# A change to a kernel

A Trainium2 kernel in raw Bass. Each change is traced through the code before it is run; then its result is given, and at the end why.

## The inputs

From the reference program:

~~~python
kernel_name = 'mk_seq_preln_d1_jaxref_r4_3ef11b'
_drawn_inputs = setup_inputs
def setup_inputs(seed: int=0):
    np.random.seed(seed)
    _w = jnp.asarray
    def _L0_attn_setup():
        import jax, jax.numpy as jnp
        import numpy as np
        HIDDEN = 1024
        NUM_HEADS = 32
        HEAD_DIM = HIDDEN // NUM_HEADS
        B, S = (2, 256)
        def _alibi_slopes(n):
            start = 2.0 ** (-2.0 ** (-(np.log2(n) - 3)))
            return np.array([start ** (i + 1) for i in range(n)], dtype=np.float32)
        key = jax.random.key(seed)
        k1, k2, k3, k4 = jax.random.split(key, 4)
        hidden_states = jax.random.normal(k1, (B, S, HIDDEN), jnp.float32)
        Wq = jax.random.normal(k2, (HIDDEN, HIDDEN), jnp.float32) * 0.02
        Wkv = jax.random.normal(k3, (HIDDEN, 2 * HEAD_DIM), jnp.float32) * 0.02
        Wo = jax.random.normal(k4, (HIDDEN, HIDDEN), jnp.float32) * 0.02
        return {'hidden_states': hidden_states, 'Wq': Wq, 'Wkv': Wkv, 'Wo': Wo}
    _L0_attn_in = _L0_attn_setup()
    def _L0_ffn_setup():
        import jax, jax.numpy as jnp
        import numpy as np
        IN_FEATURES = 1024
        def _dequantize(qweight, scale, zero_point):
            N, K_packed = qweight.shape
            groups = K_packed // 3
            p = qweight.reshape(N, groups, 3)
            v0 = p[:, :, 0] & 63
            v1 = p[:, :, 0] >> 6 & 63
            v2 = p[:, :, 1] & 63
            v3 = p[:, :, 2] & 63
            unpacked = jnp.stack([v0, v1, v2, v3], axis=2).reshape(N, groups * 4)
            unpacked = unpacked[:, :IN_FEATURES]
            return (unpacked.astype(jnp.float32) - zero_point) * scale
        key = jax.random.key(seed)
        k1, k2, k3, k4, k5 = jax.random.split(key, 5)
        x = jax.random.normal(k1, (8, 512, 1024), dtype=jnp.float32)
        qweight = jax.random.randint(k2, (1024, 768), 0, 1024, dtype=jnp.int32)
        weight_scale = jax.random.uniform(k3, (1024, 1), dtype=jnp.float32) * 0.02 + 0.001
        weight_zero_point = jax.random.uniform(k4, (1024, 1), dtype=jnp.float32) * 63.0
        bias = jax.random.normal(k5, (1024,), dtype=jnp.float32)
        return {'x': x, 'qweight': qweight, 'weight_scale': weight_scale, 'weight_zero_point': weight_zero_point, 'bias': bias}
    _L0_ffn_in = _L0_ffn_setup()
    _d = {'L0_attn_hidden_states': _L0_attn_in['hidden_states'], 'L0_attn_Wq': _L0_attn_in['Wq'], 'L0_attn_Wkv': _L0_attn_in['Wkv'], 'L0_attn_Wo': _L0_attn_in['Wo'], 'L0_ffn_qweight': _L0_ffn_in['qweight'], 'L0_ffn_weight_scale': _L0_ffn_in['weight_scale'], 'L0_ffn_weight_zero_point': _L0_ffn_in['weight_zero_point'], 'L0_ffn_bias': _L0_ffn_in['bias']}
    _x0 = _d['L0_attn_hidden_states']
    _d['L0_attn_hidden_states'] = jax.random.normal(jax.random.fold_in(jax.random.key(seed), 1), (4, 512, 1024), dtype=_x0.dtype)
    del _x0
    return _d
def setup_inputs(seed=0):
    import zlib
    import numpy as np
    out = dict(_drawn_inputs(seed))
    spreads = {}
    factors = {}
    for name, (base, spread) in spreads.items():
        noise = np.random.default_rng([zlib.crc32(name.encode()), seed]).standard_normal(out[name].shape)
        drawn = base * np.exp(spread * noise) if base else spread * noise
        out[name] = jnp.asarray(drawn.astype(out[name].dtype))
    for name, factor in factors.items():
        out[name] = (out[name] * factor).astype(out[name].dtype)
    return out
~~~

## The kernel

This version passes the check below. Parts that the changes do not touch are left out, as marked.

~~~python
from contextlib import ExitStack
import concourse.bass as bass
import numpy as np
from concourse import mybir
ALU = mybir.AluOpType
ACT = mybir.ActivationFunctionType
F32 = mybir.dt.float32
F32R = mybir.dt.float32r
BF16 = mybir.dt.bfloat16
I32 = mybir.dt.int32
P = 128
B, S, D = 4, 512, 1024
HEADS, HD = 32, 32
ROWS = B * S
CK = D // P
TPB = S // P
# ... lines 17 to 41 left out
def layer(nc, x, x_t, wq, wkv, wo, qweight_t, rows, kpos, slopes, out_t, qh_d, ql_d, ext_d, wi_d, inv_d, o_d, st_d):
    ctx = ExitStack()
    with ctx:
# ... lines 45 to 51 left out
        ident, share = sb("ident", [P, P]), sb("share", [P, P])
# ... lines 53 to 65 left out
        with ExitStack() as stage:
# ... lines 67 to 70 left out
            wkv2 = sb("wkv2", [P, CK, P], F32R)
            kv = sb("kv", [64, S])
            raw_kv = sb("raw_kv", [P, CK, 64])
            xs = sb("xs", [P, CK, S])
# ... lines 75 to 81 left out
            mean_b, rstd_b = sb("mean_b", [P, S]), sb("rstd_b", [P, 2, S])
            kt = sb("kt", [P, S])
            qt = sb("qt", [P, 2, S])
# ... lines 85 to 119 left out
        p_st = ctx.enter_context(nc.psum_tensor("p_st", [P, 3, S], F32))
# ... lines 121 to 125 left out
        p_mean = p_st[:, 2, :]
# ... lines 127 to 129 left out
        xs_in = [sem(f"xs_in{c}") for c in range(CK)]
# ... lines 131 to 135 left out
        kv_in, kv_hi, kv_lo, kv_low, kv_sum = (sem(n) for n in ("kv_in", "kv_hi", "kv_lo", "kv_low", "kv_sum"))
        wq_hi, wq_lo = sem("wq_hi"), sem("wq_lo")
        ln_stats, ln_aggr, ln_std, ln_rstd = (sem(n) for n in ("ln_stats", "ln_aggr", "ln_std", "ln_rstd"))
        st_out, mean_in, mean_done = sem("st_out"), sem("mean_in"), sem("mean_done")
        neg_mean, sq_done, st_turned, st_taken = (sem(n) for n in ("neg_mean", "sq_done", "st_turned", "st_taken"))
        rstd_in = sem("rstd_in")
        x_mid, x_hi, x_lo = sem("x_mid"), sem("x_hi"), sem("x_lo")
# ... lines 143 to 159 left out
        wi_in, wi_freed = [sem(f"wi_in{m}") for m in range(CK)], sem("wi_freed")
        x2_in = [[sem(f"x2_in{i}{h}") for h in range(2)] for i in range(2)]
        o_in = [sem(f"o_in{i}") for i in range(4)]
        inv_in = [sem(f"inv_in{i}") for i in range(2)]
        inv_1_in = [sem(f"inv_1_in{i}") for i in range(6)]
        o_norm, o_hi, o_lo = (sem(n) for n in ("o_norm", "o_hi", "o_lo"))
        tile_done, evicted = sem("tile_done"), sem("evicted")
        acc_done, pr_hi, pr_lo, summed = (sem(n) for n in ("acc_done", "pr_hi", "pr_lo", "summed"))
        centred, y_hi, y_lo, squared, sq_added = (sem(n) for n in ("centred", "y_hi", "y_lo", "squared", "sq_added"))
        ys_raw, dev_done, rstd_done, ysn_done = (sem(n) for n in ("ys_raw", "dev_done", "rstd_done", "ysn_done"))
        offset_done, pre_done, res_done = sem("offset_done"), sem("pre_done"), sem("res_done")
        stored = [[sem(f"stored{i}{h}") for h in range(2)] for i in range(2)]
        LASTB = B - 1
        BY_ACT = (6, 7, 4, 5) + tuple(range(2 * TPB, TILES))
        IN_ORDER = tuple(range(TPB)) + BY_ACT
        APART = {6: qi[:, :].bitcast(F32), 7: qw[:, :].bitcast(F32)}
# ... lines 176 to 190 stand in the diff
        MEAN, YSUM, SQUARES = range(3)
        SPILL_AT = (0, P, 3 * P, 6 * P)
        BANK, BANK_AT = (0, 0, 1, 2), (0, P, 0, 0)
        BANK_LAST = (1, 1, 2, 3)
        def xt(b, low):
            return (xt0 if b % 2 == 0 else xt1)[:, CK * low:CK * low + CK, :]
        def x_tile(T):
            return APART[T] if T in APART else xin[:, T % 3, :]
        def x_landed(T):
            if T in APART:
                return x_apart[T % 2], 16
            return x_in[T % 3], 16 * sum(i % 3 == T % 3 and i not in APART for i in range(T + 1))
        def bank(n):
            return n % 5 if n <= CK * LASTB else (n - CK * LASTB - 1) % 2
        def bank_before(n):
            return max((i for i in range(n) if bank(i) == bank(n)), default=-1)
# ... lines 207 to 219 left out
        def tile_at(kind, t, m):
            return CK * PHASES.index((kind, t)) + m
        def o_part(k, low):
            return (o_b if k // CK == 1 else o_a)[:, k % CK, low, :]
        def y_part(t, m, low):
            return o_a[:, m, low, :] if t == B - 1 else (yl if low else yh)[:, m, :]
# ... lines 226 to 249 left out
        def _(sp):
# ... lines 251 to 254 left out
            def load_x(T):
                before = max((i for i in range(T) if i % 3 == T % 3 and i not in APART), default=-1)
                if T not in APART and before in BY_ACT:
                    sp.wait_ge(sq_done, BY_ACT.index(before) + 1)
# ... lines 259 to 261 left out
            def load_xs(b, c):
                at_least(sp, x_lo, CK * (b - 1) + c + 1)
                sp.dma_start(xs[:, c, :], xt_v[:, c, b * S:(b + 1) * S]).then_inc(xs_in[c], 16)
# ... lines 265 to 267 left out
            def spread_stats(b):
                sp.wait_ge(st_out, 16 * (b + 1))
                if b > 0:
                    sp.wait_ge(mean_done, 1)
                    at_least(sp, x_mid, CK * b if b > 1 else 0)
                    sp.dma_start(mean_b[:, :], st_d[b:b + 1, 0:S].to_broadcast([P, S])).then_inc(mean_in, 16)
                at_least(sp, q_freed, CK * (b - 1))
                at_least(sp, kt_done, 4 * (b - 1))
                sp.dma_start(rstd_b[:, b % 2, :], st_d[b:b + 1, S:2 * S].to_broadcast([P, S])).then_inc(rstd_in, 16)
            def load_codes(e):
                if e % 4 != 1:
                    at_least(sp, unpacked, e)
                    sp.wait_ge(sq_done, BY_ACT.index(7) + 1)
                    sp.dma_start(qw[:, :], qw_v[e // 4, max(e % 4 - 1, 0)]).then_inc(qw_in, 16)
            def project(b):
                more = b < LASTB
                if more:
# ... lines 285 to 293 left out
                for m in range(CK):
                    if not more and m in (6, 7):
                        store_max(m - 6)
                    if not more and m in (2, 4, 6):
# ... lines 298 to 304 left out
                    if more and m == TURN_M[b] - 1:
                        store_stats(b + 1)
                    if more and m == TURN_M[b]:
# ... lines 308 to 400 left out
                if own_place(k) is not None:
                    sp.wait_ge(st_done, NU * (STEPS - 1 if own_place(k) < 4 else STEPS))
                elif 2 * CK <= k < 2 * CK + 2:
                    sp.wait_ge(o_lo, k - 3)
                else:
                    at_least(sp, o_norm, k - 5 if CK <= k < 2 * CK else k - 1)
                src = inv_d[b].rearrange("(j r) q -> j r q", j=4)[:, g:g + 1, :].to_broadcast([4, 32, S])
                sp.dma_start(inv_at(k), src).then_inc(inv_landed(k)[0], 16)
            def load_wi(m):
                if m < CK - 1:
                    sp.wait_ge(wi_freed, m + 1)
                else:
                    sp.wait_ge(tile_done, tile_at("o", 1, CK - 1) + 1)
                sp.dma_start(wi[:, m, :, :].bitcast(F32), wi_d[m]).then_inc(wi_in[m], 16)
            def store(t, m):
                sp.wait_ge(res_done, CK * t + m + 1)
# ... lines 417 to 422 stand in the diff
                load_x(T)
            for u in range(CK, 2 * CK):
                load_wq(u)
            for T in (6, 7, 3, 4, 5):
                load_x(T)
            for c in range(5):
                load_xs(1, c)
            store_stats(0)
            load_xs(1, 5)
            spread_stats(0)
            load_xs(1, 6)
            load_xs(1, 7)
            sp.dma_start(ext_d, slopes.rearrange("r h s -> r (h s)")).then_inc(ext_out, 16)
            for b in range(B):
                project(b)
            for s in range(STEPS):
# ... lines 439 to 494 left out
        def _(pool):
# ... lines 496 to 511 left out
            def o_normal(k):
                pool.wait_ge(o_in[k % 4], 16 * (k // 4) + 16)
                pool.wait_ge(*inv_landed(k))
                pool.tensor_tensor(ob[:, k % 4, :], ob[:, k % 4, :], inv_at(k), ALU.mult).then_inc(o_norm, 1)
            def o_low(k):
                pool.wait_ge(o_hi, k + 1)
                pool.tensor_tensor(o_part(k, 1), ob[:, k % 4, :], o_part(k, 0), ALU.subtract).then_inc(o_lo, 1)
# ... lines 519 to 537 left out
            def y_low(m):
                k = CK * LASTB + m
                pool.wait_ge(y_hi, k + 1)
                pool.tensor_tensor(y_part(LASTB, m, 1), xc_at(LASTB, m), y_part(LASTB, m, 0), ALU.subtract).then_inc(y_lo, 1)
            def add_offset(t, m):
                pool.wait_ge(offset_done, m + 1)
                pool.tensor_tensor(x2_part(t, m), x2_part(t, m), xc[:, m % 3, :], ALU.add).then_inc(pre_done, 1)
            pool.memset(ident[:, :], 0.0).then_inc(consts, 1)
            pool.memset(share[:, :], 1.0 / D).then_inc(consts, 1)
            pool.memset(pick[:, :], 1.0).then_inc(consts, 1)
            pool.memset(mask[:, :], ABOVE).then_inc(consts, 1)
            pool.memset(eps[:, :], EPS).then_inc(consts, 1)
            pool.wait_ge(consts, 5)
            pool.affine_select(out=ident[:, :], in_=ident[:, :], compare_op=ALU.not_equal, fill=1.0, base=0,
                               pattern=[[-1, P]], channel_multiplier=1).then_inc(consts, 1)
            own = mask[:, S - P:S]
            pool.affine_select(out=own, in_=own, compare_op=ALU.is_ge, fill=LOWEST, base=0,
                               pattern=[[-1, P]], channel_multiplier=1).then_inc(consts, 1)
            for at in (0, 8):
                pool.memset(pick[:, at:at + 7], 0.0).then_inc(consts, 1)
# ... lines 558 to 563 stand in the diff
                add(s, 0)
                cut(s, 2)
                cut(s, 3)
                add(s, 1)
            for m in range(1, CK):
                add_x2(0, m)
            for t in (1, 2, 3):
                for m in range(CK):
                    if m > 0:
                        add_x2(t, m)
                    for i in (2 * m, 2 * m + 1):
                        if 0 < i < CK:
                            add_square(t - 1, i)
                    if t == 1 and m > 4:
                        o_normal(2 * CK + m - 5)
                        o_low(2 * CK + m - 5)
                    if t == 2 and m > 3:
                        o_normal(3 * CK + m - 4)
                if t == 1:
                    for k in range(2 * CK + 3, 3 * CK):
                        o_normal(k)
                        o_low(k)
                if t == 2:
                    for k in range(3 * CK, 3 * CK + 4):
                        o_low(k)
                    for k in range(3 * CK + 4, 4 * CK):
                        o_normal(k)
                        o_low(k)
            for m in range(CK):
                y_low(m)
                if m in (2, 4, 6):
                    add_square(LASTB, m // 2)
            for m in range(4, CK):
                add_square(LASTB, m)
            for m in range(CK):
                add_offset(LASTB, m)
        @block.tensor
        def _(pe):
            def mean():
                pe.wait_ge(consts, 9)
# ... lines 604 to 612 stand in the diff
                at_least(pe, neg_mean, TPB * b)
                if b == 0:
                    pe.wait_ge(consts, 10)
                    pe.wait_ge(x_mid, CK)
                else:
                    pe.wait_ge(st_taken, b)
                pe.transpose(p_mean[0:2 * TPB, 0:P], mr[:, b % 2, :], ident[:, :]).then_inc(st_turned, 1)
            def keys_values(b, c, low):
                if not low:
                    if c == 0:
                        pe.wait_ge(kv_lo, 1)
                        at_least(pe, kv_sum, b)
                    pe.wait_ge(x_hi, CK * b + c + 1)
                    pe.matmul(p_kv, wkv2[:, c, :], xt(b, 0)[:, c, :], start=(c == 0), stop=False, skip_group_check=True)
                else:
                    pe.wait_ge(x_lo, CK * b + c + 1)
                    last = pe.matmul(p_kv[0:64, :], wkv2[:, c, 0:64], xt(b, 1)[:, c, :], start=False, stop=(c == CK - 1),
# ... lines 630 to 645 stand in the diff
                        last.then_inc(q_done, 1)
            def turn_v(b):
                pe.wait_ge(kt_done, 4 * b + 4)
                at_least(pe, vst_done, b)
                for i in range(TPB):
                    last = pe.transpose(p_vt[:, i, :], kt[:, i * P:(i + 1) * P], ident[:, :])
                last.then_inc(vt_done, 1)
# ... lines 653 to 680 stand in the diff
                if n == 0:
                    pe.wait_ge(mx_clear, 2)
                    pe.wait_ge(q_freed, CK * LASTB + 1)
                    pe.wait_ge(kst_ext, B)
                    pe.wait_ge(k_done, 2)
                if n % 16 == 0:
                    pe.wait_ge(q_in[s % 4], 64 * (s // 4) + 64)
                if qb != 1:
                    at_least(pe, max_done, n - qb - 4 + BANK_LAST[qb] + 1)
                keys = (qb + 1) * P
                pe.matmul(scores_of(n), qst[s % 4][0:R_MAX, j, qb * P:(qb + 1) * P],
                          kst[0:R_MAX, b * S:b * S + keys], start=True, stop=True).then_inc(s_done, 1)
            def free_bank(s, at):
                before = RING * s + at - 3
                if before % RING == TURN_AT:
                    at_least(pe, ml_done, min(before // RING + 2, STEPS))
                elif before >= 0:
# ... lines 698 to 718 left out
            def values(s, kb):
# ... lines 720 to 725 left out
                for h in range(4):
                    last = pe.matmul(p_o[32 * h:32 * h + 32, kb * P:S], vst[:, TPB * b + kb, :],
                                     pt[s % 2][:, h, PT_AT[kb]:PT_AT[kb] + KB_LEN[kb]], start=(kb == 0), stop=(kb == 3),
                                     tile_position=(0, 32 * h), skip_group_check=True)
                if kb == 3:
                    last.then_inc(v_done, 1)
            def totals(s, part):
# ... lines 733 to 737 left out
                for h in range(4):
                    last = pe.matmul(p_sum[32 * h:32 * h + 32, to], pick[:, 7 - g:39 - g],
                                     pt[s % 2][:, h, at:at + to.stop - to.start], start=(g == 0 and part == 0),
                                     stop=(g == GROUPS - 1 and part == 1), tile_position=(0, 32 * h), skip_group_check=True)
                if part == 1:
                    last.then_inc(pv_done, 1)
# ... lines 744 to 746 left out
            def attend(s):
                n = 4 * (4 * s + AHEAD)
                for at in range(RING):
# ... lines 750 to 753 left out
                    for _ in range((2, 1, 1)[at % 3]):
                        if n < 4 * HEADS_ALL:
                            score(n)
# ... lines 757 to 771 left out
            def out_part(t, m, c):
# ... lines 773 to 778 left out
                high, low = o_part(CK * t + c, 0), o_part(CK * t + c, 1)
                pe.matmul(ring[u % 5], woh[:, c, cols], high, start=(c == 0), stop=False)
                pe.matmul(ring[u % 5], wol[:, c, cols], high, start=False, stop=False)
                last = pe.matmul(ring[u % 5], woh[:, c, cols], low, start=False, stop=(c == CK - 1))
                if c == CK - 1:
                    last.then_inc(tile_done, 1)
                elif (t, m) == (1, CK - 1):
                    last.then_inc(wi_freed, 1)
# ... lines 787 to 792 left out
            def ffn_tile(t, m):
# ... lines 794 to 797 left out
                for c in range(CK):
# ... lines 799 to 801 left out
                    last = pe.matmul(ring[u % 5], wi[:, m, c, :], y_part(t, c, 1), start=False, stop=(c == CK - 1))
                last.then_inc(tile_done, 1)
            def over_features(t, i):
# ... lines 805 to 815 left out
                dst = (p_mean2, p_ysum, p_var)[i]
                pe.matmul(dst, share_r[:, :], pr[:, 0, :], start=True, stop=False)
                pe.matmul(dst, share_r[:, :], pr[:, 1, :], start=False, stop=True).then_inc(summed, 1)
# ... lines 819 to 859 left out
        def _(act):
            def std(T):
                act.wait_ge(ln_aggr, T + 1)
                act.activation(mv[:, T, 2:3], mv[:, T, 1:2], ACT.Sqrt, bias=eps[:, 0:1]).then_inc(ln_std, 1)
            def statistics(T):
                t, par, n = T % TPB, T // TPB % 2, BY_ACT.index(T)
# ... lines 866 to 876 left out
            def take_stats(b):
                act.wait_ge(st_turned, b + 1)
                at_least(act, st_out, 16 * b)
                act.copy(turned_st[:, :], p_mean[0:2 * TPB, 0:P]).then_inc(st_taken, 1)
            def x_high(b, c):
                act.wait_ge(x_mid, CK * b + c + 1)
                if c == 0:
                    at_least(act, q_done, CK * (b - 1))
                act.copy(xt(b, 0)[:, c, :], xs[:, c, :]).then_inc(x_hi, 1)
            def wq_high(u):
                half, c = u // CK, u % CK
                act.wait_ge(raw_in[c], 16 * half + 16)
                act.copy(wqh[:, c, half * S:(half + 1) * S], raw[:, u, :]).then_inc(wq_hi, 1)
# ... lines 890 to 893 left out
            def project(b):
                more = b < LASTB
# ... lines 896 to 898 left out
                for m in range(CK):
                    n = CK * b + m
                    if not more and m in (6, 7):
                        max_high(m - 6)
                    if not more and m == 5:
# ... lines 904 to 907 left out
                    if more and m == CK - 1:
                        for c in CENTRE[m]:
                            x_high(b + 1, c)
                    act.wait_ge(q_freed, n + 1)
                    at_least(act, q_out[m % 2], 32 * (4 * b + m // 2))
                    act.copy(qh[:, m % 2, :], qt[:, m % 2, :]).then_inc(qh_done, 1)
# ... lines 914 to 917 left out
                    if 0 < b < LASTB and m == TURN_M[b]:
                        take_stats(b + 1)
                    if more and m < CK - 1:
                        for c in CENTRE.get(m, ()):
                            x_high(b + 1, c)
# ... lines 923 to 1010 left out
                    act.wait_ge(inv_out, 16 * B)
                else:
                    act.wait_ge(evicted, tile_at("f", t - 1, CK - 1) + 1)
                    act.wait_ge(ysn_done, t)
                act.activation(dev[:, :], p_var, ACT.Sqrt, bias=eps[:, 0:1]).then_inc(dev_done, 1)
            def chain(t):
                for m in range(0, CK, 2):
                    y_high(t, m)
                    y_high(t, m + 1)
                    if m == 2:
                        pair_high(t, YSUM)
                    square(t, m)
                    square(t, m + 1)
                pair_high(t, SQUARES)
                deviation(t)
            def offset(t, m):
                act.wait_ge(ysn_done, t + 1)
# ... lines 1028 to 1043 stand in the diff
                    take_stats(0)
                for u in LATER.get(c, ()):
                    wq_high(u)
            statistics(7)
            wq_high(14)
            wq_high(15)
            statistics(4)
            statistics(5)
            for b in range(B):
                project(b)
            for s in range(STEPS):
                attend(s)
            take_o(STEPS - 1)
            take_sums(B - 1)
            for k in range(CK, 2 * CK):
                o_high(k)
            act.wait_ge(max_done, 4 * HEADS_ALL)
            act.copy(share_r[:, :], share[:, :]).then_inc(share_done, 1)
# ... lines 1062 to 1078 left out
        def _(dve):
            def moments(T):
                t, par = T % TPB, T // TPB % 2
                dve.wait_ge(*x_landed(T))
                for i in range(2):
                    dve.bn_stats(stats[:, T % 2, i, :], xin[:, T % 3, i * S:(i + 1) * S]).then_inc(ln_stats, 1)
                dve.wait_ge(ln_stats, 2 * T + 2)
                dve.bn_aggr(mv[:, T, 0:2], stats[:, T % 2, :, :].rearrange("p a b -> p (a b)")).then_inc(ln_aggr, 1)
            def rstd(T):
                t, par, n = T % TPB, T // TPB % 2, IN_ORDER.index(T)
                at_least(dve, st_turned, T // TPB - 1)
                dve.wait_ge(ln_std, n + 1)
                dve.reciprocal(mr[:, par, TPB + t:TPB + t + 1], mv[:, n % 4, 2:3]).then_inc(ln_rstd, 1)
            def centre(b, c):
                dve.wait_ge(xs_in[c], 16 * (b + 1))
                if b == 0:
                    dve.wait_ge(mean_done, 1)
                else:
                    dve.wait_ge(mean_in, 16 * b)
                dve.tensor_tensor(xs[:, c, :], xs[:, c, :], p_mean if b == 0 else mean_b[:, :],
                                  ALU.subtract if b == 0 else ALU.add).then_inc(x_mid, 1)
            def x_low(b, c):
                dve.wait_ge(x_hi, CK * b + c + 1)
                dve.tensor_tensor(xt(b, 1)[:, c, :], xs[:, c, :], xt(b, 0)[:, c, :], ALU.subtract).then_inc(x_lo, 1)
            def wq_low(u):
                half, c = u // CK, u % CK
                dve.wait_ge(wq_hi, WQ_ORDER.index(u) + 1)
                at = (slice(None), c, slice(half * S, (half + 1) * S))
                dve.tensor_tensor(wql[at], raw[:, u, :], wqh[at], ALU.subtract).then_inc(wq_lo, 1)
            def unpack(e):
                dve.wait_ge(qw_in, 16 * qw_loads(e))
                at_least(dve, wt_done, e)
                dve.wait_ge(sq_done, BY_ACT.index(6) + 1)
                if e % 4 == 1:
                    dve.tensor_scalar(qi[:, :], qw[:, :], 6, 63, ALU.logical_shift_right, ALU.bitwise_and).then_inc(unpacked, 1)
                else:
                    dve.tensor_scalar(qi[:, :], qw[:, :], 63, None, ALU.bitwise_and).then_inc(unpacked, 1)
            def keys_values(b):
                cols = slice(b * S, (b + 1) * S)
                dve.wait_ge(kv_low, b + 1)
                dve.tensor_tensor(kv[:, :], kv[:, :], p_kv[0:64, :], ALU.add).then_inc(kv_sum, 1)
                dve.wait_ge(rstd_in, 16 * (b + 1))
                dve.wait_ge(kst_ext, B)
                at_least(dve, vt_done, b)
                at_least(dve, k_done, 2 * b)
                dve.wait_ge(kv_sum, b + 1)
                for r in (0, 32, 64):
                    dve.scalar_tensor_tensor(out=kt[r:r + 32, :], in0=kv[0:32, :], scalar=SCALE, in1=rstd_b[0:32, b % 2, :],
                                             op0=ALU.mult, op1=ALU.mult).then_inc(kt_done, 1)
                dve.tensor_tensor(kt[96:P, :], kv[32:64, :], rstd_b[32:64, b % 2, :], ALU.mult).then_inc(kt_done, 1)
                dve.wait_ge(kt_done, 4 * b + 3)
                dve.tensor_copy(kst[0:96, cols], kt[0:96, :]).then_inc(k_done, 1)
                dve.wait_ge(k_done, 2 * b + 1)
                dve.tensor_tensor(kst[64:96, cols], kt[64:96, :], kst[64:96, cols], ALU.subtract).then_inc(k_done, 1)
            def scaled_q(n):
                b, m = n // CK, n % CK
                dve.wait_ge(q_done, n + 1)
                dve.wait_ge(rstd_in, 16 * (b + 1))
                at_least(dve, ql_done, n - 1)
                dve.tensor_tensor(qt[:, m % 2, :], p_q[bank(n)], rstd_b[:, b % 2, :], ALU.mult).then_inc(q_freed, 1)
            def q_low(n):
                b, m = n // CK, n % CK
                dve.wait_ge(qh_done, n + 1)
                at_least(dve, q_out[m % 2], 32 * (n // 2))
                dve.tensor_tensor(ql[:, m % 2, :], qt[:, m % 2, :], qh[:, m % 2, :], ALU.subtract).then_inc(ql_done, 1)
            def project(b):
                more = b < LASTB
                for m in range(CK):
# ... lines 1147 to 1159 stand in the diff
                            x_low(b + 1, c - 1)
                        x_low(b + 1, CK - 1)
                    scaled_q(n)
                    if n < CK * B - 1:
                        q_low(n)
                    if b == 0 and m == 1:
                        rstd(4)
                        rstd(5)
                    if 0 < b < LASTB and m in (0, 1):
                        for t in (2 * m, 2 * m + 1):
                            rstd(4 * b + 4 + t)
                    if m == (3 if b == 0 else 1):
                        keys_values(b)
                    if more and m < CK - 1:
                        for c in CENTRE.get(m, ()):
                            centre(b + 1, c)
                            if c > 0:
                                x_low(b + 1, c - 1)
            def maximum(n):
                s, j, qb = n // 16, n // 4 % 4, n % 4
                if n == 0:
                    dve.wait_ge(mx_clear, 2)
                if n % 16 == 0:
                    at_least(dve, mt_done, s - 1)
                at_least(dve, max_done, n - 3)
                if qb != 1:
                    dve.wait_ge(s_done, n + 2 if qb == 0 else n + 1)
                keys = (qb + 1) * P
                dve.tensor_tensor_reduce(spill[:, SPILL_AT[qb]:SPILL_AT[qb] + keys], scores_of(n),
                                         mask[:, S - keys:S], 1.0, LOWEST, ALU.add, ALU.max,
                                         mx[s % 2][:, n % 16:n % 16 + 1]).then_inc(max_done, 1)
            def max_low(s):
                dve.wait_ge(mh_done, s + 1)
                at_least(dve, m_in[s % 2], 32 * (s // 2))
                dve.scalar_tensor_tensor(out=ml[:, s % 2, :], in0=turned_max(s)[0:16, :], scalar=-1.0, in1=mh[:, s % 2, :],
                                         op0=ALU.mult, op1=ALU.subtract).then_inc(ml_done, 1)
            def invert(b, part):
                dve.wait_ge(sums_taken, 2 * b + 2)
                of = slice(part * 32, part * 32 + 32)
                dve.reciprocal(sums[:, of], sums[:, of]).then_inc(inv_done, 1)
            def wo_low(h):
                dve.wait_ge(wo_hi, h + 1)
                dve.tensor_tensor(wo_half(wol, h), wo_half(ob, h), wo_half(woh, h), ALU.subtract).then_inc(wo_lo, 1)
            def attend(s):
                first = 4 * (4 * s + AHEAD)
                for i in range(16):
                    if first + i < 4 * HEADS_ALL:
                        maximum(first + i)
                    if s == 0 and i == 3:
# ... lines 1209 to 1215 stand in the diff
                        invert(s // GROUPS - 1, 4 * (s % GROUPS - 2) + i // 4)
                    if i == 9 and 0 <= s - 3 < HALVES:
                        wo_low(s - 3)
                    if i == 9 and s in (20, 22, 24, 26, 28):
                        o_normal((s - 20) // 2)
# ... lines 1221 to 1226 stand in the diff
                    if s == STEPS - 1 and i == 0:
                        o_low(7)
                        for k in range(CK, CK + 6):
                            o_normal(k)
            def o_normal(k):
                dve.wait_ge(o_in[k % 4], 16 * (k // 4) + 16)
                dve.wait_ge(*inv_landed(k))
                dve.tensor_tensor(o_normal_at(k), ob[:, k % 4, :], inv_at(k), ALU.mult).then_inc(o_norm, 1)
            def o_low(k):
                dve.wait_ge(o_hi, k + 1)
                dve.tensor_tensor(o_part(k, 1), o_normal_at(k), o_part(k, 0), ALU.subtract).then_inc(o_lo, 1)
            def evict_o(t, m):
                u = tile_at("o", t, m)
                dve.wait_ge(x2_in[t % 2][m // 4], 16 * (t // 2) + 16)
                dve.wait_ge(tile_done, u + 1)
                dve.tensor_tensor(x2_part(t, m), x2_part(t, m), ring[u % 5], ALU.add).then_inc(evicted, 1)
            def pair_low(t, i):
                dve.wait_ge(pr_hi, 3 * t + i + 1)
                dve.tensor_tensor(pr[:, 1, :], squares_of(t) if i == SQUARES else acc[:, :], pr[:, 0, :],
                                  ALU.subtract).then_inc(pr_lo, 1)
            def centre2(t, m):
# ... lines 1248 to 1262 left out
                dve.tensor_tensor(xc_at(t, m), x2_part(t, m), p_mean2, ALU.subtract).then_inc(centred, 1)
            def y_low(t, m):
                k = CK * t + m
                dve.wait_ge(y_hi, k + 1)
                dve.tensor_tensor(y_part(t, m, 1), xc_at(t, m), y_part(t, m, 0), ALU.subtract).then_inc(y_lo, 1)
# ... lines 1268 to 1289 left out
                dve.tensor_tensor(ysn[:, :], p_ysum, dev[:, :], ALU.mult).then_inc(ysn_done, 1)
            def offset(t, m):
                dve.wait_ge(ysn_done, t + 1)
                dve.scalar_tensor_tensor(out=x2_part(t, m), in0=ysn[:, :], scalar=zs[:, m:m + 1], in1=x2_part(t, m),
                                         op0=ALU.mult, op1=ALU.add).then_inc(pre_done, 1)
            def evict_f(t, m):
                u, k = tile_at("f", t, m), CK * t + m
                dve.wait_ge(rstd_done, 2 * t + 2)
                at_least(dve, res_done, k - 1)
                if t == 2 and m < 2:
                    dve.wait_ge(o_lo, CK * B)
                dve.wait_ge(tile_done, u + 1)
                dve.scalar_tensor_tensor(out=scaled_at(t, m), in0=ring[u % 5], scalar=scal[:, m:m + 1], in1=dev[:, :],
                                         op0=ALU.mult, op1=ALU.mult).then_inc(evicted, 1)
            def result(t, m):
                dve.wait_ge(pre_done, CK * t + m + 1)
# ... lines 1306 to 1328 stand in the diff
            dve.wait_ge(kpos_in, 16)
            for i in range(B):
                dve.tensor_copy(kst[R_BIAS:R_END, i * S:(i + 1) * S], kt[R_BIAS:R_END, :]).then_inc(kst_ext, 1)
            rstd(7)
            wq_low(14)
            wq_low(15)
            for b in range(B):
                project(b)
            for s in range(STEPS):
                attend(s)
            for m in range(3):
                evict_o(0, m)
            o_normal(CK + 6)
            o_normal(CK + 7)
            for m in range(3, CK):
                for k in (CK + 2 * m - 6, CK + 2 * m - 5):
# ... lines 1345 to 1385 left out
def build(nc, x, x_t, wq, wkv, wo, qweight_t, rows, kpos, slopes, out_t):
# ... lines 1387 to 1393 left out
    layer(nc, x, x_t, wq, wkv, wo, qweight_t, rows, kpos, slopes, out_t, qh_d, ql_d, ext_d, wi_d, inv_d, o_d, st_d)
# ... lines 1395 to 1405 left out
def kernel(L0_attn_hidden_states, L0_attn_Wq, L0_attn_Wkv, L0_attn_Wo, L0_ffn_qweight, L0_ffn_weight_scale,
# ... lines 1407 to 1412 left out
    given = {
        "x": x, "x_t": x.reshape(ROWS, D).T, "wq": np.asarray(L0_attn_Wq)[order],
        "wkv": np.asarray(L0_attn_Wkv)[order].reshape(CK, P, 2 * HD).transpose(1, 0, 2).reshape(P, CK * 2 * HD),
# ... lines 1416 to 1429 left out
~~~

## The check

Each version is built for the chip and then run in the instruction-level simulator with its race detector on. The run must end, and the outputs must be finite and agree with the reference within bounds. A version can fail by a data race, a semaphore race, a deadlock, NaN or inf, wrong values, a read of memory that it has not written, or a refusal by the build. The simulator fills memory that was never written with NaN and refuses most reads of bytes that still belong to an earlier tile.

## Change 1, to the kernel above

~~~diff
--- before.py
+++ after.py
@@ -176,15 +176,16 @@
         CENTRE = {4: (0, 1), 5: (2, 3), 6: (4, 5), 7: (6, 7)}
         TURN_M = (2, 3, 3)
         UNPACK = {2: 0, 6: 1}
-        EARLY = {3: 0, 4: 8, 5: 16, 6: 24}
+        EARLY = {3: (4, 0, 4), 4: (0, 4, 8), 5: (0, 12, 8), 6: (0, 20, 8), 7: (0, 28, 4)}
+        TURN_IN = ((5, 3), (4, 0), (4, 0))
         x_rows = x.rearrange("b s d -> (b s) d")
         xt_v = x_t.rearrange("(c p) n -> p c n", p=P)
         wq_v = wq.rearrange("(c p) n -> p c n", p=P)
         qw_v = qweight_t.rearrange("(a p j) n -> a j p n", a=2, j=3)
         st_v = st_d.rearrange("b (i p) -> b i p", p=P)
         wi_v = wi_d.rearrange("m p e n -> p m e n")
-        pair = (qt[:, 0, :], qt[:, 1, :], mean_b[:, :], rstd_b[:, 1, :])
-        LATER = {3: (8, 9), 4: (10, 11), 6: (12, 13)}
+        pair = (qt[:, 0, :], qt[:, 1, :], mean_b[:, :])
+        LATER = {4: (8,), 5: (9, 10), 6: (11, 12), 7: (13,)}
         WQ_ORDER = [u for c in range(CK) for u in (c,) + LATER.get(c, ())] + [14, 15]
         wo_v = wo.rearrange("(c p) n -> p c n", p=P)
         PHASES = (("o", 0), ("o", 1), ("f", 0), ("o", 2), ("f", 1), ("o", 3), ("f", 2), ("f", 3))
@@ -417,6 +418,7 @@
                 sp.dma_start(out_t[m * P:(m + 1) * P, t * S:(t + 1) * S], x2_part(t, m)).then_inc(stored[t % 2][m // 4], 16)
             for c in range(CK):
                 load_xs(0, c)
+            sp.dma_start(raw_kv[:, :, :], wkv.rearrange("p (c n) -> p c n", c=CK)).then_inc(kv_in, 16)
             for u in range(CK):
                 load_wq(u)
             for T in range(3):
@@ -558,6 +560,9 @@
             pool.memset(mr[:, 0, 0:TPB], 0.0).then_inc(consts, 1)
             for m in mx:
                 pool.memset(m[:, :], 0.0).then_inc(mx_clear, 1)
+            pool.wait_ge(kv_in, 16)
+            pool.wait_ge(kv_hi, 1)
+            pool.tensor_tensor(wkv2[:, :, 64:P], raw_kv[:, :, :], wkv2[:, :, 0:64], ALU.subtract).then_inc(kv_lo, 1)
             for s in range(STEPS):
                 cut(s, 0)
                 cut(s, 1)
@@ -604,9 +609,12 @@
                 pe.wait_ge(mx_clear, 2)
                 for _ in range(10):
                     pe.matmul(p_mean[:, 0:P], share[:, :], mx[0][:, :], start=True, stop=True)
-                for i in range(4):
+                for i in range(3):
                     pe.wait_ge(pair_done, i + 1)
-                    last = pe.matmul(p_mean, share[:, :], pair[i], start=(i == 0), stop=(i == 3))
+                    pe.matmul(p_mean, share[:, :], pair[i], start=(i == 0), stop=False)
+                for c in (6, 7):
+                    pe.wait_ge(xs_in[c], 16)
+                    last = pe.matmul(p_mean, share[:, :], xs[:, c, :], start=False, stop=(c == 7))
                 last.then_inc(mean_done, 1)
             def turn_stats(b):
                 pe.wait_ge(ln_rstd, TPB * (b + 1))
@@ -630,16 +638,15 @@
                                      skip_group_check=True)
                     if c == CK - 1:
                         last.then_inc(kv_done, 1)
-            def queries(b, m, c, low):
+            def queries(b, m, c, what):
                 n, cols = CK * b + m, slice(m * P, (m + 1) * P)
                 dst, wh, wl = p_q[bank(n)], wqh[:, c, cols], wql[:, c, cols]
-                if not low:
-                    if c == 0:
+                if what < 2:
+                    if c == 0 and what == 0:
                         at_least(pe, q_freed, bank_before(n) + 1)
                     if b == 0:
-                        pe.wait_ge(wq_lo, WQ_ORDER.index(CK * (m // 4) + c) + 1)
-                    pe.matmul(dst, wh, xt(b, 0)[:, c, :], start=(c == 0), stop=False)
-                    pe.matmul(dst, wl, xt(b, 0)[:, c, :], start=False, stop=False)
+                        pe.wait_ge((wq_hi, wq_lo)[what], WQ_ORDER.index(CK * (m // 4) + c) + 1)
+                    pe.matmul(dst, (wh, wl)[what], xt(b, 0)[:, c, :], start=(c == 0 and what == 0), stop=False)
                 else:
                     last = pe.matmul(dst, wh, xt(b, 1)[:, c, :], start=False, stop=(c == CK - 1))
                     if c == CK - 1:
@@ -653,28 +660,34 @@
             def project(b):
                 together = 4 if b == 0 else 2
                 for c in range(CK):
-                    for low in (False, True):
-                        keys_values(b, c, low)
+                    if (b, c) != (0, 0):
+                        keys_values(b, c, False)
+                    else:
+                        pe.wait_ge(x_hi, 1)
+                    for what in range(2):
                         for m in range(together):
-                            queries(b, m, c, low)
+                            queries(b, m, c, what)
+                        if (b, c, what) == (0, 0, 0):
+                            keys_values(b, c, False)
+                    keys_values(b, c, True)
+                    for m in range(together):
+                        queries(b, m, c, 2)
                     if b == 0 and c == 5:
                         turn_stats(0)
                 for m in range(together, CK):
                     for c in range(CK):
-                        for low in (False, True):
-                            queries(b, m, c, low)
-                        if b == LASTB and m in EARLY:
-                            score(EARLY[m] + c)
+                        for what in range(3):
+                            queries(b, m, c, what)
+                        if b == LASTB and m in EARLY and 0 <= c - EARLY[m][0] < EARLY[m][2]:
+                            score(EARLY[m][1] + c - EARLY[m][0])
                         if b == LASTB and (m, c) == (6, 0):
                             turn_max(0)
-                        if b == LASTB and (m, c) == (7, 2):
+                        if b == LASTB and (m, c) == (7, 5):
                             turn_max(1)
-                        if b == 0 and (m, c) == (5, 3):
-                            turn_stats(1)
+                        if b < LASTB and (m, c) == TURN_IN[b]:
+                            turn_stats(b + 1)
                     if m == (7 if b == 0 else 4):
                         turn_v(b)
-                    if 0 < b < LASTB and m == TURN_M[b]:
-                        turn_stats(b + 1)
             def score(n):
                 s, j, qb = n // 16, n // 4 % 4, n % 4
                 b = s // GROUPS
@@ -1028,16 +1041,16 @@
                 act.wait_ge(sq_added, 7 * t + 7)
                 at_least(act, pre_done, CK * t + m - 2)
                 act.activation(xc[:, m % 3, :], ysn[:, :], ACT.Copy, scale=zs[:, m:m + 1]).then_inc(offset_done, 1)
-            act.dma_start(raw_kv[:, :, :], wkv.rearrange("p (c n) -> p c n", c=CK)).then_inc(kv_in, 16)
             act.dma_start(kt[R_BIAS:R_END, :], kpos).then_inc(kpos_in, 16)
             act.wait_ge(kv_in, 16)
             act.copy(wkv2[:, :, 0:64], raw_kv[:, :, :]).then_inc(kv_hi, 1)
             act.wait_ge(consts, 5)
             for c in range(CK):
-                x_high(0, c)
+                if c > 0:
+                    x_high(0, c)
                 wq_high(c)
-                if c in (1, 2, 3, 5):
-                    std((1, 2, 3, 5).index(c))
+                if c in (2, 3, 4, 5):
+                    std(c - 2)
                 if c == 5:
                     statistics(6)
                 if c == 6:
@@ -1147,13 +1160,13 @@
                     n = CK * b + m
                     if m in UNPACK:
                         unpack(2 * b + UNPACK[m])
+                    if not more and m in EARLY:
+                        for i in range(EARLY[m][2]):
+                            maximum(EARLY[m][1] + i)
+                            if m == 6 and i == 2:
+                                max_low(0)
                     if not more and m == 7:
                         max_low(1)
-                    if not more and m in EARLY:
-                        for i in range(CK):
-                            maximum(EARLY[m] + i)
-                            if m == 6 and i == 2:
-                                max_low(0)
                     if more and m == CK - 1:
                         for c in CENTRE[m]:
                             centre(b + 1, c)
@@ -1209,7 +1222,6 @@
                         q_low(CK * B - 1)
                     if s == STEPS - 2 and i == 0:
                         o_normal(5)
-                        o_normal(6)
                     if i == 3 and 0 < s < STEPS - 1:
                         max_low(s + 1)
                     if i % 4 == 1 and s > GROUPS and s % GROUPS in (2, 3, 4, 5):
@@ -1221,6 +1233,7 @@
                     if i == 9 and s in (21, 23, 25, 27, 29):
                         o_low((s - 21) // 2)
                     if s == STEPS - 2 and i == 4:
+                        o_normal(6)
                         o_low(5)
                         o_low(6)
                         o_normal(7)
@@ -1306,23 +1319,22 @@
                 dve.wait_ge(evicted, tile_at("f", t, m) + 1)
                 dve.scalar_tensor_tensor(out=x2_part(t, m), in0=scaled_at(t, m), scalar=scal[:, 2 * CK + m:2 * CK + m + 1],
                                          in1=x2_part(t, m), op0=ALU.add, op1=ALU.add).then_inc(res_done, 1)
-            dve.wait_ge(kv_in, 16)
-            dve.wait_ge(kv_hi, 1)
-            dve.tensor_tensor(wkv2[:, :, 64:P], raw_kv[:, :, :], wkv2[:, :, 0:64], ALU.subtract).then_inc(kv_lo, 1)
-            for i in range(4):
+            for i in range(3):
                 for c in (2 * i, 2 * i + 1):
                     dve.wait_ge(xs_in[c], 16)
                 dve.tensor_tensor(pair[i], xs[:, 2 * i, :], xs[:, 2 * i + 1, :], ALU.add).then_inc(pair_done, 1)
+            dve.wait_ge(mean_done, 1)
+            dve.tensor_tensor(xt(0, 0)[:, 0, :], xs[:, 0, :], p_mean, ALU.subtract).then_inc(x_hi, 1)
             centre(0, 0)
             for c in range(CK):
+                wq_low(c)
+                x_low(0, c)
                 if c + 1 < CK:
                     centre(0, c + 1)
-                x_low(0, c)
-                wq_low(c)
-                if c in (1, 2, 3, 5):
-                    rstd((1, 2, 3, 5).index(c))
-                if c in (0, 1, 2, 4):
-                    moments((0, 1, 2, 4).index(c))
+                if c in (2, 3, 4, 5):
+                    rstd(c - 2)
+                if c in (1, 2, 3, 4):
+                    moments(c - 1)
                 for u in LATER.get(c, ()):
                     wq_low(u)
             rstd(6)
~~~

### Trace

1. Hunks, in order.
 - Tables: `EARLY` becomes (first c, first score, count), `TURN_IN` is new, `pair` drops `rstd_b[:, 1, :]`, and `LATER` changes.
 - SP: the `raw_kv` load (`kv_in`) moves here from ACT.
 - Pool: the low half of `wkv2` (`kv_lo`) moves here from DVE.
 - PE `mean`: three pairs, then `xs` 6 and 7 directly, all into `p_mean`.
 - PE `queries`: three kinds, waiting on `wq_hi` or `wq_lo`.
 - PE `project`: new order, with scores and `turn_stats` moved.
 - ACT: `x_high(0, 0)` is gone and the `std` places move.
 - DVE project: `maximum` is regrouped, with `max_low(1)` after it.
 - DVE attend: `o_normal(6)` moves from i=0 to i=4.
 - DVE prologue: a direct subtract into `xt(0, 0)[:, 0, :]` increments `x_hi`. `wq_low` and `x_low` now come before the next `centre`.

2. `LATER` and `WQ_ORDER`. The order is 0,1,2,3,4,8,5,9,10,6,11,12,7,13,14,15. ACT issues `wq_high(c)` and then `LATER`. DVE issues `wq_low(c)` and then `LATER`. Both end with 14 and 15, so the counts agree. For u=0, PE waits `wq_hi` 1 and then `wq_lo` 1; for u=13 it waits 14 of each. These close on `WQ_ORDER.index(...) + 1`.

3. `raw_kv`. Its writer is the SP DMA, +16 on `kv_in`. ACT waits 16 before `wkv2[:, :, 0:64]`. Pool waits `kv_in` 16 and `kv_hi` 1 before the subtract. All operands are in SBUF, so Pool may touch them. The high and low halves of `wkv2` occupy disjoint columns, and PE waits `kv_lo` 1. Closed.

4. Mean. `pair_done` reaches 3, which covers chunks 0 to 5. Chunks 6 and 7 are read after `xs_in[6]` and `xs_in[7]` reach 16. The group starts with i=0 and stops with c=7. Could `centre(0, 6)` overwrite `xs` 6 under the matmul? DVE waits `mean_done` 1, carried by the last matmul, before any centring. Closed.

5. `x_hi` now has two incrementing engines in b=0. Can ACT's first increment satisfy the wait for 1? ACT's `x_high(0, 1)` waits `x_mid` 2, which comes from `centre(0, 1)`. DVE issues that after `x_low(0, 0)`, which has itself waited for `x_hi` 1. The DVE increment is therefore first and the counts remain ordered.

6. DVE prologue by hand, first trip:
 - op A: `xt(0, 0)[:, 0, :]` = `xs[:, 0, :]` - `p_mean`, `x_hi` -> 1.
 - op B: `centre(0, 0)` waits `xs_in[0]` 16 and `mean_done` 1, rewrites `xs[:, 0, :]` in place, `x_mid` -> 1.
 - op C: `wq_low(0)` waits `wq_hi` 1 and writes `wql`.
 - op D: `x_low(0, 0)` waits `x_hi` 1 and reads `xs[:, 0, :]` and `xt(0, 0)[:, 0, :]`.
 Which wait orders B's write before D's read? The `x_hi` value 1 comes from A, which precedes B. Before the change it came from ACT's `x_high(0, 0)`, after `act.wait_ge(x_mid, CK * b + c + 1)`, i.e. `x_mid` 1, so it carried B's completion. That route went with the removed call.

7. Could `wq_hi` 1 carry it instead? `wq_high(0)` waits only `raw_in[0]` 16. ACT's earlier work waits `kv_in` and `consts`. None depends on `x_mid`. The printed `wq_low` and `x_low` bodies hold no wait on `x_mid`, and the next `centre` comes later. B to D therefore has no semaphore edge.

8. Does DVE program order suffice? The Trainium skill (VectorE: DVE Perf Modes) says the DRAIN between DVE operations does not make a same-engine read-after-write safe. It also says that one intervening DVE operation removed the measured staleness, and C is such an operation, so silicon might give right data. The check, however, needs an ordering. The kernel guards such pairs even with operations between: `keys_values` waits `kt_done` at `4 * b + 3` with the `kt[96:P]` op in between, and `maximum` waits `max_done` at n-3 for a spill area last written four operations earlier. These suggest that queue distance is not counted as order.

9. A to B is also a read of `xs[:, 0, :]` followed by an in-place rewrite with no wait on `x_hi`. It is a write-after-read on a FIFO engine and the weaker suspicion; the same detector may report it first. Either is the same class of fault.

10. Middle trip c=3: `x_low(0, 3)` waits `x_hi` 4, from ACT after `x_mid` 4. It is ordered. Last trip c=7 waits `x_hi` 8, from ACT after `x_mid` 8. Only c=0 is exposed.

11. Moments and rstd. `moments(2)` at c=3 reuses `stats` slot 0. `rstd(0)` at c=2 has waited `ln_std` 1, which follows `ln_aggr` 1. ACT's `std(0)` at c=2 needs `moments(0)` from DVE's c=1, and ACT's c=2 `x_high` needs `centre(0, 2)`, issued at DVE's c=1 before that. No cycle appears.

12. Early scores: 0..3 at m=3, then 4..11, 12..19, 20..27, and 28..31 at m=7; 32 in all. `turn_max(0)` at (6, 0) follows 20 maxima. `turn_max(1)` at (7, 5) follows score 31 at c=3, and DVE takes maximum 31 before `max_low(1)`. No cycle shows; the body of `turn_max` is left out.

13. `turn_stats(b + 1)` for b=1, 2 is at (4, 0), needing only that trip's first queries and the `rstd` calls issued by DVE at m=0 and 1. It progresses. `o_normal(6)` still precedes `o_low(6)` and `o_normal(7)`, so the `o_norm` order is kept.

14. Weighing: deadlock, counts and operand rules close. What remains is the lost `x_mid` edge between `centre(0, 0)` and `x_low(0, 0)`, present on every schedule and met in the prologue. The doubt is whether the detector treats DVE queue order, with an operation between, as enough. The forecast is a data race on `xs[:, 0, :]`.

Verdict before the run: it fails with a data race (chance of passing: 14 in 100).

### Result

The version failed with a data race.

~~~text
RaceCondition: Single-core race (core 0)
READ(xs) without proper synchronization with prior op WRITE(xs) which is DVE instruction #5, but this READ is only synchronized with DVE instructions through #4.
Prior Instruction I-8658 : DVE TensorTensor wait:S[mean_done]>=1 out=[dt.float32@xs_set:[[4096, 128], [1, 512]]] in=[dt.float32@xs_set:[[4096, 128], [1, 512]], dt.float32@p_st_set+1024:[[1536, 128], [1, 512]]] op=AluOpType.subtract  update:S[x_mid]++1
Current Instruction I-8662 : DVE TensorTensor wait:S[x_hi]>=1 out=[dt.float32r@xt0_set+4096:[[8192, 128], [1, 512]]] in=[dt.float32@xs_set:[[4096, 128], [1, 512]], dt.float32r@xt0_set:[[8192, 128], [1, 512]]] op=AluOpType.subtract  update:S[x_lo]++1
~~~

## Trying a fix

Step 6 found it: I-8658 is `centre(0, 0)`, DVE #5, whose `x_mid` increment nothing carries to I-8662, `x_low(0, 0)`. Its `x_hi` 1 comes from the direct subtract, #4. A repair can supply `x_mid` 1 on DVE; only this chunk lost it.

~~~diff
--- before.py
+++ after.py
@@ -1327,4 +1327,5 @@
             dve.tensor_tensor(xt(0, 0)[:, 0, :], xs[:, 0, :], p_mean, ALU.subtract).then_inc(x_hi, 1)
             centre(0, 0)
+            dve.wait_ge(x_mid, 1)
             for c in range(CK):
                 wq_low(c)
~~~

The wait places the in-place write of `xs[:, 0, :]` before its read in `x_low(0, 0)`. The increment precedes the wait on the same queue and needs only `mean_done` and `xs_in[0]`, so no cycle arises, and later `x_mid` increments come after it. Chunks 1 to 7 keep ACT's route. The risk is a second fault in the moved scores, `turn_max(1)` or `o_normal(6)`, where some bodies are left out. Chance of passing: 83 in 100.

The patched version passed the check.

The pass confirms the missing `x_mid` edge as the only fault that the check met; the patched version was not run on a chip. The patch cures it, but stands one operation early: `wq_low(0)`, which never reads `xs`, now also waits for `centre(0, 0)`. The same wait placed after `wq_low(0)`, just before `x_low(0, 0)`, would leave `wq_low(0)` free of it. The forecast's risk in bodies left out did not show.

## Why change 1 failed

The rule, which the message bears out, is that on the Vector engine a read of bytes that the same engine wrote needs a wait that covers the write, or an explicit drain in between. The Trainium skill (VectorE: DVE Perf Modes) agrees that the DRAIN after each DVE operation is no such fence. Before the change, ACT's wait inside `x_high(0, 0)` gave the edge between `centre(0, 0)` and `x_low(0, 0)`.

On a chip (not run), harm is unlikely. The same page measured that one intervening DVE operation removes the staleness, and `wq_low(0)` stands between the two. That measurement covers only the forms tried.

The trace in hindsight. The forecast was right, and for the reported cause. Step 6 decided it by asking which wait orders B before D; step 7 ruled out `wq_hi`.

Step 12 is false: "follows 20 maxima". The printed waits before `turn_max(0)` prove only `max_done` 18, from score 20 (20 - 0 - 4 + 1 + 1); 21 scores precede it. Its no-cycle finding rests on the left-out `turn_max` body.

Step 13 is false: "needing only that trip's first queries and the `rstd` calls". `turn_stats` also waits for `neg_mean` and `st_taken`; for b=1 the call is `turn_stats(2)`, needing 8 and 2.

The result settles step 8's doubt: an operation between is not counted as order. Step 9's write-after-read pair still stands without a wait in the patched version, and the simulator did not report it. Of the two pairs, only the read after the write was reported.

To carry over. When work moves to another engine and keeps its semaphore, list what that semaphore's value used to prove through the old engine's own waits. Then check each later access that relied on it, reads on the same Vector queue of a buffer rewritten in place included.
